# A change to a kernel

A Trainium2 kernel in Tile for eight cores. Each change is traced through the code before it is run; then its result is given, and at the end why.

## The inputs

From the reference program:

~~~python
kernel_name = 'mk_vit_tower_cls_d1_tok_img1024_r4_01a92c'
~~~

The reference program's inputs, by name, type and shape, before any split over the cores:

~~~text
x: bfloat16 [16, 96, 96, 3]
cls_tok: bfloat16 [1, 1, 256]
L0_tok_W_proj: bfloat16 [256, 768]
L0_tok_b_proj: bfloat16 [256]
L0_tok_pos_emb: bfloat16 [36, 256]
L0_attn_Wq: bfloat16 [256, 256]
L0_attn_Wk: bfloat16 [256, 256]
L0_attn_Wv: bfloat16 [256, 256]
L0_attn_Wo: bfloat16 [256, 256]
L0_attn_bo: bfloat16 [256]
L0_attn_betas: bfloat16 [1, 4, 1, 1]
L0_attn_mem: bfloat16 [4, 64, 64]
L0_attn_z: bfloat16 [4, 64, 1]
L0_ffn_ln_gamma: bfloat16 [256]
L0_ffn_ln_beta: bfloat16 [256]
L0_ffn_router_w: bfloat16 [8, 256]
L0_ffn_w12: bfloat16 [8, 2048, 256]
L0_ffn_w3: bfloat16 [8, 256, 1024]
~~~

## The kernel

This version passes the check below.

~~~python
from concourse import mybir
F32 = mybir.dt.float32
BF = mybir.dt.bfloat16
F32R = mybir.dt.float32r
ET = mybir.EngineType
ALU = mybir.AluOpType
ACTF = mybir.ActivationFunctionType
AX = mybir.AxisListType
T = 74
TP = 80
NR = 8
D = 256
CAP = 185
CW = 186
ST = (93, 92)
S0 = (0, 93)
NEG = -1.0e30
EPS = 1e-5
def input_shard_spec():
    e = ("core_a", "core_b", "hbm")
    return {
        "x": (e, None, None, None),
        "L0_ffn_w12": (e, None, None),
        "L0_ffn_w3": (e, None, None),
    }
def kernel(tc, ins, outs):
    nc = tc.nc
    V, A, P, G, SP = nc.vector, nc.scalar, nc.tensor, nc.gpsimd, nc.sync
    out = outs[0][:, :, :]
    ins = {k: v[tuple(slice(None) for _ in v.shape)] for k, v in ins.items()}
    with tc.sbuf_pool(name="const", bufs=1) as cp, tc.psum_pool(name="ptr", bufs=2) as ptr, \
            tc.psum_pool(name="pf", bufs=5) as pf, \
            tc.psum_pool(name="pw", bufs=1) as pwm, \
            tc.manual_schedule(engines={ET.PE, ET.Activation, ET.DVE}):
        def sb(shape, dt, name):
            return cp.tile(shape, dt, name=name)
        def pst(cols):
            return ptr.tile([128, cols], F32, name="tr")
        def psf(cols):
            return pf.tile([128, cols], F32, name="f")
        def pairs(ap):
            return ap.bitcast(F32)
        def asel(t_ap, pattern, op, fill, base, cm):
            G.affine_select(out=t_ap, in_=t_ap, pattern=pattern, compare_op=op, fill=fill, base=base,
                            channel_multiplier=cm)
        x = ins["x"]
        wp = sb([128, 2, 768], BF, "wp")
        wpv = ins["L0_tok_W_proj"].rearrange("(o p) d -> p o d", p=128)
        xp = sb([72, 768], BF, "xp")
        def xload(eng, j):
            eng.dma_start(out=xp[12 * j:12 * j + 12, :].rearrange("p (a f) -> p a f", a=16),
                          in_=x[:, :, 16 * j:16 * j + 16, :].rearrange("b (i a) q c -> (b i) a (q c)", a=16))
        def wload(key, name, pat="(o p) d -> p o d"):
            t = sb([128, 2, D], BF, name)
            SP.dma_start(out=t[:], in_=ins[key].rearrange(pat, **({"j": 2} if "j" in pat else {"p": 128})))
            return t
        zer = sb([128, 512], BF, "zer")
        idf = sb([128, 128], F32, "idf")
        idb = sb([128, 128], BF, "idb")
        amat = sb([128, D], BF, "amat")
        st1 = sb([T, 9], F32, "st1")
        st2 = sb([T, 9], F32, "st2")
        pt = [sb([128, 2, 37], F32, "pt%d" % c) for c in range(3)]
        sel = sb([128, 2, 37], BF, "sel")
        mw = sb([T, 452], BF, "mw")
        mask = mw[:, 0:4 * T].rearrange("p (h k) -> p h k", h=4)
        maskT = sb([T, 4, T], BF, "maskT")
        qz = sb([128, 2, 2, T], F32R, "qz")
        rz = sb([128, 2, T], F32, "rz")
        rb = sb([128, T], F32, "rb")
        nid = sb([T, T], F32, "nid")
        mzf = sb([128, 2, 130], F32, "mzf")
        mt = sb([128, 2, 64], BF, "mt")
        zt = sb([128, 2], BF, "zt")
        bom = sb([128, D + 16], BF, "bom")
        hbx = sb([T, 16], F32, "hbx")
        selb = sb([128, T], BF, "selb")
        vx = sb([T, 4, 66], F32R, "vx")
        tri = sb([128, 128], BF, "tri")
        trj = sb([128, 128], BF, "trj")
        iota = sb([128, CW], BF, "iota")
        rI = sb([128, 5, 129], BF, "rI")
        xf = sb([TP, D], BF, "xf")
        msk = sb([TP, 8], BF, "msk")
        wgt = sb([TP, 8], BF, "wgt")
        A.preload_act_table_set("natural_log_exp_and_others")
        V.memset(zer[:], 0.0)
        V.memset(idf[:], 0.0)
        V.memset(amat[:], 0.0)
        V.memset(sel[:], 0.0)
        V.memset(mw[:], 0.0)
        V.memset(maskT[:], 0.0)
        for c in range(3):
            V.memset(pt[c][:], 0.0)
        V.memset(bom[:], 0.0)
        V.memset(st1[:], 0.0)
        V.memset(st1[:, 8:9], D * EPS)
        V.memset(st2[:], 0.0)
        V.memset(st2[:, 8:9], D * EPS * EPS / (1.0 + EPS))
        V.memset(selb[:], 0.0)
        V.memset(selb[0:1, :], 1.0)
        V.memset(vx[:].bitcast(F32), 1.0)
        V.memset(rz[:], 0.0)
        V.memset(mzf[:], 0.0)
        V.memset(tri[:], 1.0)
        V.memset(trj[:], 1.0)
        V.memset(xf[:], 0.0)
        V.memset(msk[:], 0.0)
        V.memset(wgt[:], 0.0)
        gbb = [sb([128, 2], BF, "gbb%d" % i) for i in range(3)]
        betab = sb([128, 4], BF, "betab")
        with tc.manual_schedule(engines={ET.Pool, ET.SP}):
            xload(G, 4)
            xload(G, 5)
            asel(idf[:], [[-1, 128]], ALU.not_equal, 1.0, 0, 1)
            asel(sel[0:37], [[0, 2], [-1, 37]], ALU.not_equal, 1.0, 0, 1)
            asel(mask, [[0, 4], [-1, T]], ALU.is_ge, NEG, 0, 1)
            asel(sel[0:38], [[0, 2], [-1, 37]], ALU.is_ge, 1.0, 37000, -1000)
            asel(mask[:, :, 0:37], [[0, 4], [0, 37]], ALU.is_ge, NEG, 36, -1)
            asel(maskT[:], [[0, 4], [1, T]], ALU.is_ge, NEG, 0, -1)
            asel(maskT[:, :, 37:T], [[0, 4], [0, 37]], ALU.is_ge, NEG, -37, 1)
            G.dma_start(out=gbb[0][:], in_=ins["L0_ffn_ln_gamma"].rearrange("(p j) -> p j", j=2))
            SP.dma_start(out=wp[:], in_=wpv)
            for j in range(4):
                xload(SP, j)
            SP.dma_start(out=amat[1:37, :], in_=ins["L0_tok_pos_emb"])
            SP.dma_start(out=amat[0:1, :], in_=ins["cls_tok"].rearrange("a b d -> (a b) d"))
            SP.dma_start(out=amat[37:38, :], in_=ins["L0_tok_b_proj"].unsqueeze(0))
            wq = wload("L0_attn_Wq", "wq")
            wk = wload("L0_attn_Wk", "wk")
            rw = sb([NR, D], BF, "rw")
            SP.dma_start(out=rw[:], in_=ins["L0_ffn_router_w"])
            wv = wload("L0_attn_Wv", "wv")
            wo = wload("L0_attn_Wo", "wo", "(p j) d -> p j d")
            mem = ins["L0_attn_mem"].rearrange("(c q) d e -> q d c e", q=2)
            for q in range(2):
                SP.dma_start(out=mt[64 * q:64 * q + 64], in_=mem[q])
            SP.dma_start(out=zt[:], in_=ins["L0_attn_z"].rearrange("(c q) d o -> (q d) (c o)", q=2))
            SP.dma_start(out=bom[0:1, 0:D], in_=ins["L0_attn_bo"].unsqueeze(0))
            SP.dma_start(out=betab[:], in_=ins["L0_attn_betas"].rearrange("a h b c -> (a h b c)").partition_broadcast(128))
            w12 = sb([128, 2, 8, D], BF, "w12")
            w12v = ins["L0_ffn_w12"].rearrange("e (u p o) d -> p (e u) o d", u=2, p=128)
            SP.dma_start(out=w12[:, 0], in_=w12v[:, 0])
            for i, k in enumerate(("L0_ffn_ln_beta", "L0_attn_bo")):
                SP.dma_start(out=gbb[i + 1][:], in_=ins[k].rearrange("(p j) -> p j", j=2))
            SP.dma_start(out=w12[:, 1], in_=w12v[:, 1])
            w3 = sb([128, 2, 1024], BF, "w3")
            SP.dma_start(out=w3[:], in_=ins["L0_ffn_w3"].rearrange("e (o p) f -> p (e o) f", p=128))
            gcf = sb([128, 2, 2], F32, "gcf")
            asel(tri[:], [[1, 128]], ALU.is_gt, 0.0, 0, -1)
            asel(trj[:], [[1, 128]], ALU.is_ge, 0.0, 0, -1)
            G.iota(iota[:], [[1, CW]], base=0, channel_multiplier=0, allow_small_or_imprecise_dtypes=True)
            G.memset(iota[:, CAP:CW], -5.0)
            G.tensor_copy(out=gcf[:, 0, :], in_=gbb[0][:])
            G.tensor_copy(out=rI[:, :, 0:128], in_=idf[:].unsqueeze(1).to_broadcast([128, 5, 128]))
            for q in range(2):
                rows = slice(64 * q, 64 * q + 64)
                G.tensor_copy(out=mzf[rows, :, 64 * q:64 * q + 64], in_=mt[rows])
                G.tensor_copy(out=mzf[rows, :, 128 + q:129 + q], in_=zt[rows].unsqueeze(2))
        V.tensor_copy(out=idb[:], in_=idf[:])
        V.tensor_scalar(out=nid[:], in0=idf[0:T, 0:T], scalar1=-1.0, scalar2=None, op0=ALU.mult)
        idr = sb([T, T], F32R, "idr")
        G.tensor_copy(out=idr[:], in_=idf[0:T, 0:T])
        ge = sb([128, 8], F32, "ge")
        wm = pwm.tile([128, 512], F32, name="wm")
        def warm(n, cols=256):
            for _ in range(n):
                P.matmul(wm[:, 0:cols], lhsT=zer[:, 0:128], rhs=zer[:, 0:cols], start=True, stop=True)
        wpt = [sb([128, D], F32, "wpt%d" % c) for c in range(3)]
        pse = [pst(512), pst(512), psf(512)]
        hp = psf(512)
        P.matmul(hp[0:T, 0:D + 16], lhsT=zer[:, 0:T], rhs=zer[:, 0:D + 16], start=True, stop=False)
        warm(2 * 5)
        for c in range(3):
            for o in range(2):
                P.transpose(out=pse[c][:, o * 128:(o + 1) * 128], in_=pairs(wp[:, o, :])[:, c * 128:(c + 1) * 128], identity=idf[:])
            (A.copy if c else V.tensor_copy)(out=wpt[c][:], in_=pse[c][:, 0:256])
        xps = [psf(512), psf(512), psf(512)]
        for c in range(3):
            P.transpose(out=xps[c][:, 0:72], in_=pairs(xp[:])[:, c * 128:(c + 1) * 128], identity=idf[0:72, 0:72])
        for c in range(3):
            V.tensor_copy(out=pt[c][:, :, 1:37].rearrange("p b (i j) -> p b i j", j=6),
                          in_=xps[c][:, 0:72].rearrange("p (j b i) -> p b i j", j=6, b=2))
        lts = [pt[c][:].rearrange("p b n -> p (b n)").bitcast(BF).rearrange("p (n j) -> p n j", j=2) for c in range(3)]
        rts = [wpt[c][:].bitcast(BF).rearrange("p (n j) -> p n j", j=2) for c in range(3)]
        for c in range(3):
            lt, rt = lts[c], rts[c]
            for j in range(2):
                P.matmul(hp[0:T, 0:D], lhsT=lt[:, :, j], rhs=rt[:, :, j], start=False, stop=False)
        P.matmul(hp[0:T, 0:D], lhsT=sel[:].rearrange("p b n -> p (b n)"), rhs=amat[:], start=False, stop=True)
        def wT(name, extra=0):
            t = sb([128, D + extra], F32, name)
            return t, t[:].bitcast(BF).rearrange("p (n j) -> p n j", j=2)
        wqt, wqb = wT("wqt")
        wkt, wkb = wT("wkt")
        wvt, wvb = wT("wvt", 16)
        def wtr(src):
            ps = pst(512)
            for o in range(2):
                P.transpose(out=ps[:, o * 128:(o + 1) * 128], in_=pairs(src[:, o, :]), identity=idf[:])
            return ps
        mv1 = sb([T, 2], F32, "mv1")
        lv1 = sb([T, 1], F32, "lv1")
        r1 = sb([T, 1], F32, "r1")
        rwt = sb([128, 2, 8], BF, "rwt")
        rwg = sb([128, 2, 8], F32, "rwg")
        rwc = sb([128, 2, 8], F32, "rwc")
        V.bn_stats(out=st1[:, 0:6], in_=hp[0:T, 0:D])
        V.bn_aggr(out=mv1[:], in_=st1[:])
        sc = psf(512)
        P.matmul(sc[:, 0:452], lhsT=idb[0:T, :], rhs=mw[:], start=True, stop=True)
        for jd in range(2):
            hT1 = sc[:, 300 + jd * T:300 + (jd + 1) * T]
            for c in range(3):
                for j in range(2):
                    P.matmul(hT1, lhsT=rts[c][:, jd::2, j], rhs=lts[c][:, :, j], start=False, stop=False, skip_group_check=True)
            P.matmul(hT1, lhsT=amat[:, jd::2], rhs=sel[:].rearrange("p b n -> p (b n)"), start=False, stop=False, skip_group_check=True)
        pq = wtr(wq)
        prw = wm[:, 256:512]
        P.matmul(sc[:, 300:300 + 2 * T], lhsT=mv1[:, 0:1].to_broadcast([T, 128]), rhs=nid[:].unsqueeze(1).to_broadcast([T, 2, T]),
                 start=False, stop=True, skip_group_check=True)
        V.tensor_copy(out=wqt[:], in_=pq[:, 0:D])
        A.activation(out=lv1[:], in_=mv1[:, 1:2], func=ACTF.Ln)
        A.activation(out=r1[:], in_=lv1[:], func=ACTF.Exp, scale=-0.5)
        rp = wm[:, 384:384 + T]
        P.matmul(rp, lhsT=r1[:].to_broadcast([T, 128]), rhs=idf[0:T, 0:T], start=True, stop=True)
        pk = wtr(wk)
        xh = sb([128, 2, T], BF, "xh")
        xl = sb([128, 2, T], BF, "xl")
        xpsv = sc[:, 300:300 + 2 * T].rearrange("p (j n) -> p j n", j=2)
        A.copy(out=xh[:], in_=xpsv)
        A.copy(out=rb[:], in_=rp)
        A.copy(out=wkt[:], in_=pk[:, 0:D])
        V.tensor_tensor(out=xl[:], in0=xpsv, in1=xh[:], op=ALU.subtract)
        for q in range(2):
            V.tensor_copy(out=rz[64 * q:64 * q + 64, q, :], in_=rb[64 * q:64 * q + 64])
        wox = sb([128, 2, D + 16], F32R, "wox")
        sT = psf(512)
        qp = psf(512)
        kp = psf(512)
        for w, dst in ((wqb, qp), (wkb, kp)):
            for i, xx in enumerate((xh, xl)):
                for c in range(2):
                    for j in range(2):
                        P.matmul(dst[:, c * T:(c + 1) * T], lhsT=w[:, c * 128:(c + 1) * 128, j], rhs=xx[:, j, :],
                                 start=(i == 0 and c == 0 and j == 0), stop=(i == 1 and c == 1 and j == 1))
                if dst is qp and i == 0:
                    P.matmul(sT[0:T, 0:4 * T], lhsT=idb[0:T, 0:T], rhs=maskT[:].rearrange("p h k -> p (h k)"), start=True, stop=False)
                if dst is qp and i == 1:
                    for j in range(2):
                        P.matmul(prw[:, j * 8:j * 8 + 8], lhsT=rw[:, j::2], rhs=idb[0:8, 0:8], start=True, stop=True)
        pv = wtr(wv)
        A.copy(out=wvt[:, 0:D], in_=pv[:, 0:D])
        kT = sb([128, 2, T], F32R, "kT")
        eq = sb([128, 2, T], F32, "eq")
        qs = sb([128, 2, T], F32, "qs")
        qpv = qp[:, 0:2 * T].rearrange("p (c n) -> p c n", c=2)
        V.tensor_tensor(out=qz[:], in0=qpv.unsqueeze(1).to_broadcast([128, 2, 2, T]), in1=rz[:].unsqueeze(2).to_broadcast([128, 2, 2, T]), op=ALU.mult)
        V.tensor_tensor(out=kT[:], in0=kp[:, 0:2 * T].rearrange("p (c n) -> p c n", c=2), in1=rb[:].unsqueeze(1).to_broadcast([128, 2, T]), op=ALU.mult)
        pw = pst(512)
        pwv = pw[:].rearrange("p (c n j) -> p c n j", c=2, j=2)
        for c in range(2):
            for j in range(2):
                P.matmul(pwv[:, c, :, j], lhsT=wo[:, j, c * 128:(c + 1) * 128], rhs=idb[:], start=True, stop=True)
        V.tensor_tensor(out=qs[:], in0=qpv, in1=rb[:].unsqueeze(1).to_broadcast([128, 2, T]), op=ALU.mult)
        V.tensor_scalar(out=eq[:], in0=qs[:], scalar1=0.0, scalar2=None, op0=ALU.min)
        A.activation(out=eq[:], in_=eq[:], func=ACTF.Exp)
        A.activation(out=ge[:, 0:4], in_=betab[:], func=ACTF.Exp, scale=-1.0)
        A.activation(out=ge[:, 4:8], in_=betab[:], func=ACTF.Exp, scale=1.0)
        A.copy(out=wox[:, :, 0:D], in_=pw[:].rearrange("p (c n) -> p c n", c=2))
        for h in (0, 2, 1, 3):
            P.matmul(sc[0:T, h * T:(h + 1) * T], lhsT=qz[:, h % 2, h // 2, :], rhs=kT[:, h // 2, :], start=False, stop=True, skip_group_check=True)
        for h in (0, 2, 1, 3):
            P.matmul(sT[0:T, h * T:(h + 1) * T], lhsT=kT[:, h // 2, :], rhs=qz[:, h % 2, h // 2, :], start=False, stop=False)
        G.tensor_scalar(out=ge[:], in0=ge[:], scalar1=1.0, scalar2=1.0e30, op0=ALU.add, op1=ALU.min)
        G.tensor_copy(out=vx[:, :, 64:65], in_=ge[0:T, 4:8].unsqueeze(2))
        nm = sb([T, 4], BF, "nm")
        sq = sb([128, 2, T], F32, "sq")
        V.tensor_reduce(out=nm[:], in_=sc[0:T, 0:4 * T].rearrange("p (h k) -> p h k", h=4), axis=AX.X, op=ALU.max, negate=True)
        V.tensor_copy(out=rwt[:], in_=prw[:, 0:16].rearrange("p (j n) -> p j n", j=2))
        V.tensor_tensor(out=rwg[:], in0=rwt[:], in1=gbb[0][:].unsqueeze(2).to_broadcast([128, 2, 8]), op=ALU.mult)
        V.scalar_tensor_tensor(out=sq[:], in0=qs[:], scalar=0.0, in1=eq[:], op0=ALU.max, op1=ALU.add)
        vp = psf(512)
        for n, (xx, j) in enumerate(((xh, 0), (xh, 1), (xl, 0), (xl, 1))):
            P.matmul(vp[0:T, 0:D], lhsT=xx[:, j, :], rhs=wvb[:, 0:D, j], start=(n == 0), stop=(n == 3))
        for h in range(4):
            P.matmul(sT[0:T, h * T:(h + 1) * T], lhsT=nm[:, h:h + 1].to_broadcast([T, T]), rhs=idb[0:T, 0:T], start=False, stop=(h == 3))
        pm = prw[:, 16:24]
        for j in range(2):
            P.matmul(pm, lhsT=gbb[0][:, j:j + 1].to_broadcast([128, 128]), rhs=rwt[:, j, :], start=(j == 0), stop=(j == 1))
        pT = sb([T, 4, T], F32R, "pT")
        A.activation(out=pT[:], in_=sT[0:T, 0:4 * T].rearrange("p (h k) -> p h k", h=4), func=ACTF.Exp)
        V.tensor_scalar(out=vx[:, :, 0:64], in0=vp[0:T, 0:D].rearrange("p (h e) -> p h e", h=4), scalar1=r1[:], scalar2=None, op0=ALU.mult)
        V.scalar_tensor_tensor(out=rwc[:], in0=pm.unsqueeze(1).to_broadcast([128, 2, 8]), scalar=-1.0 / D, in1=rwg[:], op0=ALU.mult, op1=ALU.add)
        rhv = [wvb[:, D + 8 * t:D + 8 * t + 8, :].rearrange("p n j -> p j n") for t in range(2)]
        G.tensor_copy(out=rhv[0], in_=rwc[:])
        G.tensor_tensor(out=rhv[1], in0=rwc[:], in1=rhv[0], op=ALU.subtract)
        am = [psf(512), pst(512)]
        P.matmul(am[0][0:T, 0:130], lhsT=sq[:, 0, :], rhs=mzf[:, 0, :], start=True, stop=True)
        P.matmul(am[1][0:T, 0:130], lhsT=sq[:, 1, :], rhs=mzf[:, 1, :], start=True, stop=True)
        av = psf(512)
        avv = av[0:T, 0:264].rearrange("p (h e) -> p h e", h=4)
        for h in range(4):
            P.matmul(avv[:, h, :], lhsT=pT[:, h, :], rhs=vx[:, h, :], start=True, stop=True)
        for n, (xx, j) in enumerate(((xh, 0), (xh, 1), (xl, 0), (xl, 1))):
            P.matmul(vp[0:T, D:D + 16], lhsT=xx[:, j, :], rhs=wvb[:, D:D + 16, j], start=(n == 0), stop=(n == 3))
        pmt = prw[:, 64:80]
        for c in range(2):
            for n, (t, j) in enumerate(((0, 0), (0, 1), (1, 0), (1, 1))):
                P.matmul(pmt[:, c * 8:c * 8 + 8], lhsT=wo[:, j, c * 128:(c + 1) * 128], rhs=wvb[:, D + 8 * t:D + 8 * t + 8, j], start=(n == 0), stop=(n == 3))
        pmtv = pmt.rearrange("p (c n) -> p c n", c=2)
        pc = prw[0:T, 32:40]
        for j in range(2):
            P.matmul(pc, lhsT=gbb[1][:, j:j + 1].to_broadcast([128, T]), rhs=rwt[:, j, :], start=(j == 0), stop=(j == 1))
        cbc = sb([T, 8], F32, "cbc")
        den = sb([T, 2, 2], F32, "den")
        oa = [sb([T, 128], F32R, "oa%d" % c) for c in range(2)]
        for c in range(2):
            V.scalar_tensor_tensor(out=den[:, c, :], in0=am[c][0:T, 128:130], scalar=1e-6, in1=ge[0:T, 2 * c:2 * c + 2],
                                   op0=ALU.add, op1=ALU.mult)
        V.reciprocal(out=den[:], in_=den[:])
        for q in range(2):
            A.activation(out=oa[0][:, 64 * q:64 * q + 64], in_=am[0][0:T, 64 * q:64 * q + 64], func=ACTF.Copy, scale=den[:, 0, q:q + 1])
        w12t = [[sb([128, 4, 128], F32, "w12t%d%d" % (u, g)) for g in range(2)] for u in range(2)]
        def f12(u, g, late=0):
            ps = pst(512)
            def tr(o):
                P.transpose(out=ps[:, o * 128:(o + 1) * 128], in_=pairs(w12[:, u, 4 * g + o, :]), identity=idf[:])
            for o in range(4 - late):
                tr(o)
            def ev(eng, cs=slice(0, 512)):
                eng(out=w12t[u][g][:].rearrange("p o n -> p (o n)")[:, cs], in_=ps[:, cs])
            return (ev, tr) if late else ev
        w12b = [[w12t[u][g][:].bitcast(BF).rearrange("p o (n j) -> p o n j", j=2) for g in range(2)] for u in range(2)]
        w3t = [sb([128, 2, D], F32, "w3t%d" % g) for g in range(2)]
        w3v = [pairs(w3[:, o, :]).rearrange("p (n q) -> p q n", q=4) for o in range(2)]
        def f3(g):
            ps = psf(512)
            for c in range(2):
                for o in range(2):
                    P.transpose(out=ps[:, c * 256 + o * 128:c * 256 + (o + 1) * 128], in_=w3v[o][:, 2 * g + c, :], identity=idf[:])
            def ev(eng, cs=slice(0, 2)):
                eng(out=w3t[g][:, cs, :], in_=ps[:].rearrange("p (c n) -> p c n", c=2)[:, cs, :])
            return ev
        w3b = [w3t[g][:].bitcast(BF).rearrange("p c (n j) -> p c n j", j=2) for g in range(2)]
        rs = sb([T, 4], F32, "rs")
        oq = sb([T, 4, 64], F32R, "oq")
        V.reciprocal(out=rs[:], in_=avv[:, :, 64])
        for c in range(2):
            V.tensor_tensor(out=oq[:, 2 * c:2 * c + 2], in0=avv[:, 2 * c:2 * c + 2, 0:64], in1=rs[:, 2 * c:2 * c + 2].unsqueeze(2).to_broadcast([T, 2, 64]), op=ALU.mult)
        V.tensor_tensor(out=oa[1][:].rearrange("p (q e) -> p q e", q=2), in0=am[1][0:T, 0:128].rearrange("p (q e) -> p q e", q=2),
                        in1=den[:, 1, :].unsqueeze(2).to_broadcast([T, 2, 64]), op=ALU.mult)
        A.copy(out=wox[:, :, D:D + 8], in_=pmtv)
        V.tensor_tensor(out=wox[:, :, D + 8:D + 16], in0=pmtv, in1=wox[:, :, D:D + 8].bitcast(F32), op=ALU.subtract)
        V.tensor_copy(out=cbc[:], in_=pc)
        V.tensor_copy(out=hbx[:], in_=vp[0:T, D:D + 16])
        h2 = hp
        for j in range(2):
            P.matmul(h2[0:T, D:D + 16], lhsT=gbb[2][:, j:j + 1].to_broadcast([128, T]), rhs=wvb[:, D:D + 16, j], start=False, stop=True, skip_group_check=True)
        P.matmul(h2[0:T, 0:D + 16], lhsT=selb[:], rhs=bom[:], start=False, stop=True, skip_group_check=True)
        ot = psf(512)
        oT = sb([128, 2, T], F32R, "oT")
        oqf = oq[:].rearrange("p h e -> p (h e)")
        e0, tr0 = f12(0, 0, 3)
        for n, (src, c) in enumerate(((oqf[:, 0:128], 0), (oa[0][:], 0), (oqf[:, 128:256], 1), (oa[1][:], 1))):
            P.matmul(ot[:, c * T:(c + 1) * T], lhsT=src, rhs=idr[:], start=(n == 0), stop=(n == 3))
        for o in range(1, 4):
            tr0(o)
        A.copy(out=oT[:], in_=ot[:, 0:2 * T].rearrange("p (c n) -> p c n", c=2))
        P.matmul(h2[0:T, D:D + 16], lhsT=idf[0:T, 0:T], rhs=hbx[:], start=False, stop=True, skip_group_check=True)
        for c in range(2):
            P.matmul(h2[0:T, 0:D + 16], lhsT=oT[:, c, :], rhs=wox[:, c, :], start=False, stop=True, skip_group_check=True)
        e0(A.copy)
        e1 = f12(1, 0)
        e2 = f12(0, 1)
        mv2 = sb([T, 2], F32, "mv2")
        lv2 = sb([T, 1], F32, "lv2")
        r2 = sb([T, 1], F32, "r2")
        nmr = sb([T, 1], F32, "nmr")
        lr = sb([T, 8], F32, "lr")
        lg = sb([T, 8], F32, "lg")
        m8 = sb([T, 8], F32, "m8")
        V.bn_stats(out=st2[:, 0:6], in_=h2[0:T, 0:D])
        V.bn_aggr(out=mv2[:], in_=st2[:])
        A.activation(out=lv2[:], in_=mv2[:, 1:2], func=ACTF.Ln, scale=1.0 + EPS)
        A.activation(out=r2[:], in_=lv2[:], func=ACTF.Exp, scale=-0.5)
        e2(A.copy)
        V.tensor_reduce(out=lr[:], in_=h2[0:T, D:D + 16].rearrange("p (t n) -> p n t", t=2), axis=AX.X, op=ALU.add)
        e1(V.tensor_copy, slice(0, 256))
        V.scalar_tensor_tensor(out=lg[:], in0=lr[:], scalar=r2[:], in1=cbc[:, 0:8], op0=ALU.mult, op1=ALU.add)
        V.tensor_scalar(out=nmr[:], in0=mv2[:, 0:1], scalar1=r2[:], scalar2=-1.0, op0=ALU.mult, op1=ALU.mult)
        V.tensor_scalar(out=lg[:], in0=lg[:], scalar1=1.0e4, scalar2=-1.0e4, op0=ALU.min, op1=ALU.max)
        A.activation(out=xf[0:T, :], in_=h2[0:T, 0:D], func=ACTF.Identity, scale=r2[:], bias=nmr[:])
        V.max(out=m8[:], in_=lg[:])
        V.tensor_scalar(out=msk[0:T, :], in0=lg[:], scalar1=m8[:, 1:2], scalar2=None, op0=ALU.is_ge)
        dl = sb([T, 8], F32, "dl")
        ex = sb([T, 8], F32, "ex")
        me = sb([T, 8], F32, "me")
        ssum = sb([T, 1], F32, "ssum")
        V.tensor_scalar(out=dl[:], in0=lg[:], scalar1=m8[:, 0:1], scalar2=None, op0=ALU.subtract)
        e1(V.tensor_copy, slice(256, 512))
        A.activation(out=ex[:], in_=dl[:], func=ACTF.Exp)
        A.preload_act_table(ACTF.Silu)
        V.tensor_copy(out=gcf[:, 1, :], in_=gbb[1][:])
        V.scalar_tensor_tensor(out=me[:], in0=lg[:], scalar=m8[:, 1:2], in1=ex[:], op0=ALU.is_ge, op1=ALU.mult, accum_out=ssum[:])
        V.tensor_scalar(out=ssum[:], in0=ssum[:], scalar1=1e-12, scalar2=None, op0=ALU.add)
        xall = sb([128, 5, D], BF, "xall")
        rall = sb([128, 5], BF, "rall")
        wall = sb([128, 5], BF, "wall")
        con = [sb([128, NR, T], BF, "con%d" % h) for h in range(2)]
        rcv = [sb([128, NR, T], BF, "rcv%d" % h) for h in range(2)]
        fin = [sb([T, 128], BF, "fin%d" % h) for h in range(2)]
        fall = sb([T, NR, D], BF, "fall")
        with tc.collective(replica_groups=[list(range(8))],
                           shared_outs=[xall[:], rall[:], wall[:], rcv[0][:], rcv[1][:], fall[:]], sems=7) as cc:
            s0, s1, s2, s3, s4, s5, s6 = cc.sems
            cc.remote_dma_broadcast_einops(rall[:], msk[:], remote_sem=s1, rearrange="R (p c) S -> S (R p) c", sizes={"c": 5})
            cc.remote_dma_broadcast_einops(xall[:], xf[:], remote_sem=s0, repeat="R (p c) f -> S (R p) c f", sizes={"c": 5})
            V.reciprocal(out=ssum[:], in_=ssum[:])
            V.tensor_scalar(out=wgt[0:T, :], in0=me[:], scalar1=ssum[:], scalar2=None, op0=ALU.mult)
            cc.remote_dma_broadcast_einops(wall[:], wgt[:], remote_sem=s5, rearrange="R (p c) S -> S (R p) c", sizes={"c": 5})
            e3 = f12(1, 1)
            e5 = f3(1)
            warm(2, 256)
            e3(A.copy)
            e5(A.copy)
            cc.wait_inc(s1, 16, acquire=[rall[:]])
            pp = wm[:, 500:505]
            for c in range(4, -1, -1):
                P.matmul(pp[:, 0:c + 1], lhsT=tri[:], rhs=rall[:, c:c + 1].to_broadcast([128, c + 1]), start=(c == 4), stop=False)
                if c < 4:
                    P.matmul(pp[:, c + 1:5], lhsT=trj[:], rhs=rall[:, c:c + 1].to_broadcast([128, 4 - c]), start=False, stop=(c == 0))
            posm = sb([128, 5], F32, "posm")
            S = [sb([128, CW], BF, "S%d" % r) for r in range(5)]
            V.scalar_tensor_tensor(out=posm[:], in0=rall[:], scalar=-1000.0, in1=pp[:, 0:5], op0=ALU.mult, op1=ALU.add)
            xg = [psf(512), psf(512)]
            e4 = f3(0)
            warm(0, 128)
            for r in range(5):
                V.tensor_scalar(out=S[r][:], in0=iota[:], scalar1=posm[:, r:r + 1], scalar2=1000.0, op0=ALU.subtract, op1=ALU.is_equal)
                if r == 0:
                    cc.wait_inc(s0, 16, acquire=[xall[:]])
                    cc.wait_inc(s5, 16, acquire=[wall[:]])
                for j in range(2):
                    P.matmul(xg[j][:, 0:CW], lhsT=xall[:, r, j::2], rhs=S[r][:], start=(r == 0), stop=(r == 4))
            G.tensor_copy(out=rI[:, :, 128:129], in_=wall[:].unsqueeze(2))
            xgs = sb([128, 2, CW], BF, "xgs")
            V.tensor_scalar(out=xgs[:, 0, :], in0=xg[0][:, 0:CW], scalar1=gcf[:, 0, 0:1], scalar2=gcf[:, 1, 0:1], op0=ALU.mult, op1=ALU.add)
            A.activation(out=xgs[:, 1, :], in_=xg[1][:, 0:CW], func=ACTF.Identity, scale=gcf[:, 0, 1:2], bias=gcf[:, 1, 1:2])
            hT = [sb([128, 2, CW], BF, "hT%d" % c) for c in range(4)]
            sg = [sb([128, 2, CW], F32, "sg%d" % c) for c in range(4)]
            PT = [sb([ST[s], NR, TP], BF, "PT%d" % s) for s in range(2)]
            def gu(c):
                gp, up = psf(512), (psf, pst, pst, psf)[c](512)
                for dst, u in ((gp, 0), (up, 1)):
                    for k in range(2):
                        for j in range(2):
                            o = 2 * c + k
                            P.matmul(dst[:, k * CW:(k + 1) * CW], lhsT=w12b[u][o // 4][:, o % 4, :, j], rhs=xgs[:, j, :], start=(j == 0), stop=(j == 1))
                A.activation(out=sg[c][:].rearrange("p k n -> p (k n)"), in_=gp[:, 0:2 * CW], func=ACTF.Silu)
                V.tensor_tensor(out=hT[c][:].rearrange("p k n -> p (k n)"), in0=up[:, 0:2 * CW],
                                in1=sg[c][:].rearrange("p k n -> p (k n)"), op=ALU.mult)
            wp8 = [sb([ST[s], 5], F32, "wp8%d" % s) for s in range(2)]
            ws = [sb([ST[s], 1], F32, "ws%d" % s) for s in range(2)]
            def ptt(s, g):
                pb = wm if s and g else (psf if s else pst)(512)
                c0, m = 3 * g, 3 - g
                pv = pb[0:ST[s], 0:129 * m].rearrange("p (c n) -> p c n", c=m)
                for c in range(m):
                    P.matmul(pv[:, c, :], lhsT=S[c0 + c][:, S0[s]:S0[s] + ST[s]], rhs=rI[:, c0 + c, :], start=True, stop=True)
                cpy = A.copy if s else V.tensor_copy
                cpy(out=PT[s][:].rearrange("p r (n c) -> p c r n", c=5)[:, c0:c0 + m],
                    in_=pv[:, :, 0:128].rearrange("p c (r n) -> p c r n", r=NR))
                cpy(out=wp8[s][:, c0:c0 + m].unsqueeze(2), in_=pv[:, :, 128:129])
            for s in range(2):
                for g in range(2):
                    ptt(s, g)
            gu(0)
            e4(A.copy, slice(0, 1))
            gu(1)
            e4(A.copy, slice(1, 2))
            gu(2)
            gu(3)
            h2s = sb([T, D], F32, "h2s")
            A.copy(out=h2s[:], in_=h2[0:T, 0:D])
            for s in range(2):
                V.tensor_reduce(out=ws[s][:], in_=wp8[s][:], axis=AX.X, op=ALU.add)
            ysb = [[sb([ST[s], 128], BF, "ysb%d%d" % (h, s)) for s in range(2)] for h in range(2)]
            yp = [[psf(512), psf(512)] for h in range(2)]
            ny = [[0, 0], [0, 0]]
            def ymm(h, s, c):
                for k in range(2):
                    P.matmul(yp[h][s][0:ST[s], 0:128], lhsT=hT[c][:, k, S0[s]:S0[s] + ST[s]], rhs=w3b[c // 2][:, c % 2, h * 128:h * 128 + 128, k],
                             start=(ny[h][s] == 0), stop=(ny[h][s] == 7))
                    ny[h][s] += 1
            for c in range(3):
                for s in range(2):
                    ymm(0, s, c)
            ymm(1, 0, 0)
            ymm(1, 1, 0)
            ymm(0, 0, 3)
            ymm(0, 1, 3)
            for c in range(1, 4):
                for s in range(2):
                    ymm(1, s, c)
            for h in range(2):
                for s in range(2):
                    if s:
                        A.activation(out=ysb[h][s][:], in_=yp[h][s][0:ST[s], 0:128], func=ACTF.Copy, scale=ws[s][:])
                    else:
                        V.tensor_scalar(out=ysb[h][s][:], in0=yp[h][s][0:ST[s], 0:128], scalar1=ws[s][:], scalar2=None, op0=ALU.mult)
            for h in range(2):
                ops = [pst(512), pst(512)] if h else [psf(512), wm]
                for g in range(2):
                    for s in range(2):
                        P.matmul(ops[g][:, 0:4 * T], lhsT=ysb[h][s][:], rhs=PT[s][:, 4 * g:4 * g + 4, 0:T], start=(s == 0), stop=(s == 1))
                    (A.copy if g else V.tensor_copy)(out=con[h][:, 4 * g:4 * g + 4, :].rearrange("p r n -> p (r n)"), in_=ops[g][:, 0:4 * T])
            for h in range(2):
                cc.remote_dma_broadcast_einops(rcv[h][:], con[h][:], remote_sem=(s2, s3)[h], rearrange="R p S n -> S p R n")
            warm(4, 256)
            for h in range(2):
                fp = psf(512)
                cc.wait_inc((s2, s3)[h], 16, acquire=[rcv[h][:]])
                for r in range(NR):
                    P.matmul(fp[0:T, 0:128], lhsT=rcv[h][:, r, :], rhs=idb[:], start=(r == 0), stop=(r == NR - 1))
                V.tensor_tensor(out=fin[h][:], in0=fp[0:T, 0:128], in1=h2s[:, h * 128:(h + 1) * 128], op=ALU.add)
                cc.remote_dma_broadcast_einops(fall[:, :, h * 128:(h + 1) * 128], fin[h][:], remote_sem=(s4, s6)[h], repeat="R p f -> S p R f")
            cc.wait_inc(s4, 16, acquire=[fall[:]])
            cc.wait_inc(s6, 16, acquire=[fall[:]])
        SP.dma_start(out=out.rearrange("b t d -> (b t) d").rearrange("(r p) d -> p r d", p=T), in_=fall[:])
~~~

## The check

Each version is built for the chip and then run in the instruction-level simulator with its race detector on. The run must end, and the outputs must be finite and agree with the reference within bounds. A version can fail by a data race, a semaphore race, a deadlock, NaN or inf, wrong values, a read of memory that it has not written, or a refusal by the build. The simulator fills memory that was never written with NaN and refuses most reads of bytes that still belong to an earlier tile. Tile gives a tile its slot at its first write; tiles of one tag take their slots in the order in which the code first writes them, while other ready work may be reordered; a deadlock over slots is found when the kernel is built.

## Change 1, to the kernel above

~~~diff
--- before.py
+++ after.py
@@ -256,7 +256,8 @@
         qs = sb([128, 2, T], F32, "qs")
         qpv = qp[:, 0:2 * T].rearrange("p (c n) -> p c n", c=2)
         V.tensor_tensor(out=qz[:], in0=qpv.unsqueeze(1).to_broadcast([128, 2, 2, T]), in1=rz[:].unsqueeze(2).to_broadcast([128, 2, 2, T]), op=ALU.mult)
-        V.tensor_tensor(out=kT[:], in0=kp[:, 0:2 * T].rearrange("p (c n) -> p c n", c=2), in1=rb[:].unsqueeze(1).to_broadcast([128, 2, T]), op=ALU.mult)
+        for c in range(2):
+            V.tensor_tensor(out=kT[:, c, :], in0=kp[:, c * T:(c + 1) * T], in1=rb[:], op=ALU.mult)
         pw = pst(512)
         pwv = pw[:].rearrange("p (c n j) -> p c n j", c=2, j=2)
         for c in range(2):
@@ -268,40 +269,39 @@
         A.activation(out=ge[:, 0:4], in_=betab[:], func=ACTF.Exp, scale=-1.0)
         A.activation(out=ge[:, 4:8], in_=betab[:], func=ACTF.Exp, scale=1.0)
         A.copy(out=wox[:, :, 0:D], in_=pw[:].rearrange("p (c n) -> p c n", c=2))
-        for h in (0, 2, 1, 3):
+        for h in range(4):
             P.matmul(sc[0:T, h * T:(h + 1) * T], lhsT=qz[:, h % 2, h // 2, :], rhs=kT[:, h // 2, :], start=False, stop=True, skip_group_check=True)
-        for h in (0, 2, 1, 3):
+        for h in range(4):
             P.matmul(sT[0:T, h * T:(h + 1) * T], lhsT=kT[:, h // 2, :], rhs=qz[:, h % 2, h // 2, :], start=False, stop=False)
         G.tensor_scalar(out=ge[:], in0=ge[:], scalar1=1.0, scalar2=1.0e30, op0=ALU.add, op1=ALU.min)
         G.tensor_copy(out=vx[:, :, 64:65], in_=ge[0:T, 4:8].unsqueeze(2))
         nm = sb([T, 4], BF, "nm")
         sq = sb([128, 2, T], F32, "sq")
         V.tensor_reduce(out=nm[:], in_=sc[0:T, 0:4 * T].rearrange("p (h k) -> p h k", h=4), axis=AX.X, op=ALU.max, negate=True)
+        V.scalar_tensor_tensor(out=sq[:], in0=qs[:], scalar=0.0, in1=eq[:], op0=ALU.max, op1=ALU.add)
         V.tensor_copy(out=rwt[:], in_=prw[:, 0:16].rearrange("p (j n) -> p j n", j=2))
-        V.tensor_tensor(out=rwg[:], in0=rwt[:], in1=gbb[0][:].unsqueeze(2).to_broadcast([128, 2, 8]), op=ALU.mult)
-        V.scalar_tensor_tensor(out=sq[:], in0=qs[:], scalar=0.0, in1=eq[:], op0=ALU.max, op1=ALU.add)
         vp = psf(512)
-        for n, (xx, j) in enumerate(((xh, 0), (xh, 1), (xl, 0), (xl, 1))):
+        def vmm(n):
+            xx, j = ((xh, 0), (xh, 1), (xl, 0), (xl, 1))[n]
             P.matmul(vp[0:T, 0:D], lhsT=xx[:, j, :], rhs=wvb[:, 0:D, j], start=(n == 0), stop=(n == 3))
+        for n in range(3):
+            vmm(n)
         for h in range(4):
             P.matmul(sT[0:T, h * T:(h + 1) * T], lhsT=nm[:, h:h + 1].to_broadcast([T, T]), rhs=idb[0:T, 0:T], start=False, stop=(h == 3))
+        vmm(3)
+        pT = sb([T, 4, T], F32R, "pT")
+        A.activation(out=pT[:], in_=sT[0:T, 0:4 * T].rearrange("p (h k) -> p h k", h=4), func=ACTF.Exp)
+        V.tensor_scalar(out=vx[:, :, 0:64], in0=vp[0:T, 0:D].rearrange("p (h e) -> p h e", h=4), scalar1=r1[:], scalar2=None, op0=ALU.mult)
+        am = [psf(512), pst(512)]
+        P.matmul(am[0][0:T, 0:130], lhsT=sq[:, 0, :], rhs=mzf[:, 0, :], start=True, stop=True)
         pm = prw[:, 16:24]
         for j in range(2):
             P.matmul(pm, lhsT=gbb[0][:, j:j + 1].to_broadcast([128, 128]), rhs=rwt[:, j, :], start=(j == 0), stop=(j == 1))
-        pT = sb([T, 4, T], F32R, "pT")
-        A.activation(out=pT[:], in_=sT[0:T, 0:4 * T].rearrange("p (h k) -> p h k", h=4), func=ACTF.Exp)
-        V.tensor_scalar(out=vx[:, :, 0:64], in0=vp[0:T, 0:D].rearrange("p (h e) -> p h e", h=4), scalar1=r1[:], scalar2=None, op0=ALU.mult)
-        V.scalar_tensor_tensor(out=rwc[:], in0=pm.unsqueeze(1).to_broadcast([128, 2, 8]), scalar=-1.0 / D, in1=rwg[:], op0=ALU.mult, op1=ALU.add)
-        rhv = [wvb[:, D + 8 * t:D + 8 * t + 8, :].rearrange("p n j -> p j n") for t in range(2)]
-        G.tensor_copy(out=rhv[0], in_=rwc[:])
-        G.tensor_tensor(out=rhv[1], in0=rwc[:], in1=rhv[0], op=ALU.subtract)
-        am = [psf(512), pst(512)]
-        P.matmul(am[0][0:T, 0:130], lhsT=sq[:, 0, :], rhs=mzf[:, 0, :], start=True, stop=True)
-        P.matmul(am[1][0:T, 0:130], lhsT=sq[:, 1, :], rhs=mzf[:, 1, :], start=True, stop=True)
         av = psf(512)
         avv = av[0:T, 0:264].rearrange("p (h e) -> p h e", h=4)
         for h in range(4):
             P.matmul(avv[:, h, :], lhsT=pT[:, h, :], rhs=vx[:, h, :], start=True, stop=True)
+        P.matmul(am[1][0:T, 0:130], lhsT=sq[:, 1, :], rhs=mzf[:, 1, :], start=True, stop=True)
         for n, (xx, j) in enumerate(((xh, 0), (xh, 1), (xl, 0), (xl, 1))):
             P.matmul(vp[0:T, D:D + 16], lhsT=xx[:, j, :], rhs=wvb[:, D:D + 16, j], start=(n == 0), stop=(n == 3))
         pmt = prw[:, 64:80]
@@ -309,16 +309,14 @@
             for n, (t, j) in enumerate(((0, 0), (0, 1), (1, 0), (1, 1))):
                 P.matmul(pmt[:, c * 8:c * 8 + 8], lhsT=wo[:, j, c * 128:(c + 1) * 128], rhs=wvb[:, D + 8 * t:D + 8 * t + 8, j], start=(n == 0), stop=(n == 3))
         pmtv = pmt.rearrange("p (c n) -> p c n", c=2)
-        pc = prw[0:T, 32:40]
-        for j in range(2):
-            P.matmul(pc, lhsT=gbb[1][:, j:j + 1].to_broadcast([128, T]), rhs=rwt[:, j, :], start=(j == 0), stop=(j == 1))
         cbc = sb([T, 8], F32, "cbc")
         den = sb([T, 2, 2], F32, "den")
         oa = [sb([T, 128], F32R, "oa%d" % c) for c in range(2)]
-        for c in range(2):
+        def dn(c):
             V.scalar_tensor_tensor(out=den[:, c, :], in0=am[c][0:T, 128:130], scalar=1e-6, in1=ge[0:T, 2 * c:2 * c + 2],
                                    op0=ALU.add, op1=ALU.mult)
-        V.reciprocal(out=den[:], in_=den[:])
+        dn(0)
+        V.reciprocal(out=den[:, 0, :], in_=den[:, 0, :])
         for q in range(2):
             A.activation(out=oa[0][:, 64 * q:64 * q + 64], in_=am[0][0:T, 64 * q:64 * q + 64], func=ACTF.Copy, scale=den[:, 0, q:q + 1])
         w12t = [[sb([128, 4, 128], F32, "w12t%d%d" % (u, g)) for g in range(2)] for u in range(2)]
@@ -346,13 +344,14 @@
         rs = sb([T, 4], F32, "rs")
         oq = sb([T, 4, 64], F32R, "oq")
         V.reciprocal(out=rs[:], in_=avv[:, :, 64])
-        for c in range(2):
-            V.tensor_tensor(out=oq[:, 2 * c:2 * c + 2], in0=avv[:, 2 * c:2 * c + 2, 0:64], in1=rs[:, 2 * c:2 * c + 2].unsqueeze(2).to_broadcast([T, 2, 64]), op=ALU.mult)
+        dn(1)
+        V.tensor_tensor(out=oq[:, 0:2], in0=avv[:, 0:2, 0:64], in1=rs[:, 0:2].unsqueeze(2).to_broadcast([T, 2, 64]), op=ALU.mult)
+        V.reciprocal(out=den[:, 1, :], in_=den[:, 1, :])
+        V.tensor_tensor(out=oq[:, 2:4], in0=avv[:, 2:4, 0:64], in1=rs[:, 2:4].unsqueeze(2).to_broadcast([T, 2, 64]), op=ALU.mult)
         V.tensor_tensor(out=oa[1][:].rearrange("p (q e) -> p q e", q=2), in0=am[1][0:T, 0:128].rearrange("p (q e) -> p q e", q=2),
                         in1=den[:, 1, :].unsqueeze(2).to_broadcast([T, 2, 64]), op=ALU.mult)
         A.copy(out=wox[:, :, D:D + 8], in_=pmtv)
         V.tensor_tensor(out=wox[:, :, D + 8:D + 16], in0=pmtv, in1=wox[:, :, D:D + 8].bitcast(F32), op=ALU.subtract)
-        V.tensor_copy(out=cbc[:], in_=pc)
         V.tensor_copy(out=hbx[:], in_=vp[0:T, D:D + 16])
         h2 = hp
         for j in range(2):
@@ -370,6 +369,14 @@
         P.matmul(h2[0:T, D:D + 16], lhsT=idf[0:T, 0:T], rhs=hbx[:], start=False, stop=True, skip_group_check=True)
         for c in range(2):
             P.matmul(h2[0:T, 0:D + 16], lhsT=oT[:, c, :], rhs=wox[:, c, :], start=False, stop=True, skip_group_check=True)
+        pc = prw[0:T, 32:40]
+        for j in range(2):
+            P.matmul(pc, lhsT=gbb[1][:, j:j + 1].to_broadcast([128, T]), rhs=rwt[:, j, :], start=(j == 0), stop=(j == 1))
+        V.tensor_tensor(out=rwg[:], in0=rwt[:], in1=gbb[0][:].unsqueeze(2).to_broadcast([128, 2, 8]), op=ALU.mult)
+        V.scalar_tensor_tensor(out=rwc[:], in0=pm.unsqueeze(1).to_broadcast([128, 2, 8]), scalar=-1.0 / D, in1=rwg[:], op0=ALU.mult, op1=ALU.add)
+        rhv = [wvb[:, D + 8 * t:D + 8 * t + 8, :].rearrange("p n j -> p j n") for t in range(2)]
+        G.tensor_copy(out=rhv[0], in_=rwc[:])
+        G.tensor_tensor(out=rhv[1], in0=rwc[:], in1=rhv[0], op=ALU.subtract)
         e0(A.copy)
         e1 = f12(1, 0)
         e2 = f12(0, 1)
@@ -385,6 +392,7 @@
         A.activation(out=lv2[:], in_=mv2[:, 1:2], func=ACTF.Ln, scale=1.0 + EPS)
         A.activation(out=r2[:], in_=lv2[:], func=ACTF.Exp, scale=-0.5)
         e2(A.copy)
+        V.tensor_copy(out=cbc[:], in_=pc)
         V.tensor_reduce(out=lr[:], in_=h2[0:T, D:D + 16].rearrange("p (t n) -> p n t", t=2), axis=AX.X, op=ALU.add)
         e1(V.tensor_copy, slice(0, 256))
         V.scalar_tensor_tensor(out=lg[:], in0=lr[:], scalar=r2[:], in1=cbc[:, 0:8], op0=ALU.mult, op1=ALU.add)
~~~

### Trace

1. The hunks, in the diff's order.
- The `kT` multiply becomes two per-chunk multiplies (`kp` bank, `rb`, `kT`).
- The score matmul order becomes `range(4)` (`sc`, `sT`).
- `sq` moves ahead of `rwt`; `rwg` leaves this spot.
- `vp` goes through `vmm(n)`: three before the `nm` matmuls and the fourth after.
- `pT`, `vx` and `am[0]` move ahead of `pm`.
- `rwc`, `rhv` and the two `G.` writes leave this spot.
- `am[1]` moves behind the four `avv` matmuls.
- `pc` leaves this spot.
- `den` is split into `dn(0)` and `dn(1)`, each with its own reciprocal.
- `oq` is unrolled, with the second reciprocal between its two multiplies.
- `cbc` leaves this spot.
- After the `oT` matmuls into `h2`, `pc`, `rwg`, `rwc`, `rhv` and the two `G.` writes reappear.
- `cbc` reappears before `lr`.

2. `kT` split. `kp[:, c * T:(c + 1) * T]` is [128, 74] and `rb[:]` is [128, 74]. The output `kT[:, c, :]` is [128, 74]. c=0 covers columns 0:74 and c=1 covers 74:148, together the old 0:148. Each multiply has one PSUM and one SBUF tensor input, which the Vector engine allows. All of `kT` is written before the first score matmul.

3. Score order. Each of h = 0, 1, 2, 3 touches its own columns h*74:(h+1)*74 of `sc` and `sT`. All use `start=False` over columns that the mask matmul already wrote. For `sc` the mask wrote 0:452 with `start=True`, so its bits are set on those columns. Order among disjoint columns changes no sum.

4. `vmm`. n=0 starts the group with (`xh`, 0), n=1 is (`xh`, 1), n=2 is (`xl`, 0), and after the four `nm` matmuls n=3 is (`xl`, 1) with stop. Could the interleaved `sT` matmuls disturb the open group? By the Trainium skill's PSUM page a `first_mm` clears one bank's bits. `sT` is another bank, and those matmuls carry `start=False` anyway. `vx` reads `vp` after `vmm(3)` in the code. The group is intact.

5. PSUM slots. Tag `f` has 5 slots. `hp`, `sc`, `sT`, `qp` and `kp` fill them when `vp` is first written. `vp` and then `am[0]` can take the banks of `qp` (last read by `qs`) and `kp` (last read by the `kT` multiplies). `av` can take `sc` after `nm`, and `ot` can take `sT` after `pT`. The order of first writes, `vp`, `am[0]`, `av`, `ot`, is as before. Tag `tr`: `am[1]` follows `pw` and can take the bank of `pv`, whose reader is the copy into `wvt[:, 0:D]`. Moving `am[1]` behind `av` adds no wait on something later, because `pT` and `vx` do not need `am[1]`. No cycle appears.

6. `pm` and `rwt`. `rwt` is written by the Vector engine from `prw[:, 0:16]` before the code reaches `pm`. `pm` sits in `wm` columns 272:280 and is now read by `rwc` much later. Do other matmuls in `wm` overwrite it first? `pmt` is at `prw` 64:80, which is 320:336. `pc` is at `prw` 32:40, which is 288:296. All are disjoint from 272:280. A `start=True` there clears bits and not data, so the `pm` values survive.

7. `rhv`, the largest move. The bytes are `wvt` columns 256:272, since `rhv = [wvb[:, D + 8 * t:D + 8 * t + 8, :]...]`. `wT("wvt", 16)` gives a [128, 272] F32 tile. Who writes columns 256:272? `A.copy(out=wvt[:, 0:D], in_=pv[:, 0:D])` writes columns 0:256 only. No memset of `wvt` exists among the memsets at the top. The only other writers are `G.tensor_copy(out=rhv[0], ...)`, for columns 256:264, and `G.tensor_tensor(out=rhv[1], ...)`, for 264:272.

8. Who reads those columns, and where do the reads now stand?
- `P.matmul(vp[0:T, D:D + 16], ..., rhs=wvb[:, D:D + 16, j], ...)`, directly after `am[1]`.
- `P.matmul(pmt[:, c * 8:c * 8 + 8], ..., rhs=wvb[:, D + 8 * t:D + 8 * t + 8, j], ...)`, eight times.
- `P.matmul(h2[0:T, D:D + 16], ..., rhs=wvb[:, D:D + 16, j], ...)`, twice.

None of the three was moved past the `G.` writes. Those writes now follow the two `oT` matmuls into `h2`.

9. Could scheduling put the writes first? PE issues in code order under `tc.manual_schedule(engines={ET.PE, ...})`. Pool is outside that list here, but dependencies come from the traced access order. The reads are traced before the writes, so this is a write-after-read: the Pool copy must wait for the matmuls. In addition, `rwg` and `rwc` stand in the Vector engine's manual order after `hbx`, whose input is the first of these matmuls' output. No schedule puts the writes first.

10. First trip of the `vp[0:T, 256:272]` group, n=0: lhsT is `xh[:, 0, :]`, and rhs is 16 bf16 columns of `wvt` 256:272 with j=0, on 128 partitions. None of these bytes was written. `wvt` is made once, in the `const` pool under its own name, and no loop runs around these lines, so no earlier loop turn has filled them. n=3 reads the j=1 halves, equally unwritten. The contents are NaN fill, which would pass through `hbx`, `wox[:, :, D:D + 16]`, `h2`, `lr` and `lg`.

11. `den`. `dn(0)` reads `am[0]` before its reciprocal, and `oa[0]` uses `den[:, 0, ...]` only. `dn(1)` and its reciprocal precede the `oa[1]` multiply. Every half is written before its use.

12. `pc` and `cbc`. `pc` is written before `V.tensor_copy(out=cbc[:], in_=pc)`, and `lg` reads `cbc` afterwards. The matmuls into `wm` before that use other columns. This move is sound.

13. Weighing. The `kT`, score, `vmm`, `den`, `pc` and `cbc` moves hold. The move of `rwc` and `rhv` leaves the router columns of `wvt` unwritten at three sets of matmuls, on every schedule. The first met is the `vp[0:T, D:D + 16]` group. NaN further on would be only its consequence, so the forecast is a read of memory never written, with NaN as the nearest other label.

Verdict before the run: it reads memory that it has not written, or goes out of bounds (chance of passing: 2 in 100).

### Result

The version read memory that it had not written, or went out of bounds.

~~~text
concourse.bass_interp.WorkerFailure: Worker process crashed during simulation: 1 (exit code 1), 2 (exit code 1), 3 (exit code 1), 4 (exit code 1), 5 (exit code 1), 6 (exit code 1), 7 (exit code 1), 8 (exit code 1)
Worker 1 raised RuntimeError: Attempt to read data for sbuf tensor wvt_288 (id: 57) accessed memory that's uninitialized
(The other workers' errors are in this exception's `raised`, and on stderr.)
~~~

## Trying a fix

Steps 7, 8 and 10 found this fault. The message's `wvt_288` is the kernel's `wvt`, and its uninitialized bytes are the router columns 256:272 that those steps name; workers 1 to 8 run the same code. The fill has to precede the `vp[0:T, D:D + 16]` group.

~~~diff
--- before.py
+++ after.py
@@ -303,4 +303,9 @@
             P.matmul(avv[:, h, :], lhsT=pT[:, h, :], rhs=vx[:, h, :], start=True, stop=True)
         P.matmul(am[1][0:T, 0:130], lhsT=sq[:, 1, :], rhs=mzf[:, 1, :], start=True, stop=True)
+        V.tensor_tensor(out=rwg[:], in0=rwt[:], in1=gbb[0][:].unsqueeze(2).to_broadcast([128, 2, 8]), op=ALU.mult)
+        V.scalar_tensor_tensor(out=rwc[:], in0=pm.unsqueeze(1).to_broadcast([128, 2, 8]), scalar=-1.0 / D, in1=rwg[:], op0=ALU.mult, op1=ALU.add)
+        rhv = [wvb[:, D + 8 * t:D + 8 * t + 8, :].rearrange("p n j -> p j n") for t in range(2)]
+        G.tensor_copy(out=rhv[0], in_=rwc[:])
+        G.tensor_tensor(out=rhv[1], in0=rwc[:], in1=rhv[0], op=ALU.subtract)
         for n, (xx, j) in enumerate(((xh, 0), (xh, 1), (xl, 0), (xl, 1))):
             P.matmul(vp[0:T, D:D + 16], lhsT=xx[:, j, :], rhs=wvb[:, D:D + 16, j], start=(n == 0), stop=(n == 3))
@@ -373,9 +378,4 @@
         for j in range(2):
             P.matmul(pc, lhsT=gbb[1][:, j:j + 1].to_broadcast([128, T]), rhs=rwt[:, j, :], start=(j == 0), stop=(j == 1))
-        V.tensor_tensor(out=rwg[:], in0=rwt[:], in1=gbb[0][:].unsqueeze(2).to_broadcast([128, 2, 8]), op=ALU.mult)
-        V.scalar_tensor_tensor(out=rwc[:], in0=pm.unsqueeze(1).to_broadcast([128, 2, 8]), scalar=-1.0 / D, in1=rwg[:], op0=ALU.mult, op1=ALU.add)
-        rhv = [wvb[:, D + 8 * t:D + 8 * t + 8, :].rearrange("p n j -> p j n") for t in range(2)]
-        G.tensor_copy(out=rhv[0], in_=rwc[:])
-        G.tensor_tensor(out=rhv[1], in0=rwc[:], in1=rhv[0], op=ALU.subtract)
         e0(A.copy)
         e1 = f12(1, 0)
~~~

Both `rhv` halves are now written before all three sets of readers, so Tile makes the matmuls wait for the two Pool writes. `rwc` needs only `pm` and `rwt`, both earlier in code, so the manual orders of the Vector and Tensor engines form no cycle. No tile or slot is added. The remaining risk is a second fault in the other moves, such as the late `pc` or the split `den`; their reads and writes look ordered. Chance of passing: 94 in 100.

The patched version passed the check.

The run confirms that filling the router columns before their readers passes the check; the patched version was not run on a chip. This cures the fault. It gives up placing the router writes behind the `oT` matmuls, though they stay behind `am[1]`. The block could stand anywhere between `pm` and the first reader. The forecast's "needs only `pm` and `rwt`" is false: `rwc` also takes `in1=rwg[:]`, which reads `gbb[0]`. No hunk was run alone.

## Why change 1 failed

The deciding rule comes from the check: a version can fail by a read of memory that it has not written, as these matmuls' reads of `wvt` are refused here, and the copy into `wvt[:, 0:D]` does not cover the columns behind it. Before change 1 both `G.` writes stood ahead of the `am` matmuls, so Tile made every later reader wait for them.

A chip would be harmed (not run): TensorE multiplies whatever those bytes hold, and that reaches the router logits through `hbx`, `wox` and `lr`.

The trace in hindsight. The forecast was right. Step 7 decided it, by listing every writer of `wvt` columns 256:272; steps 8 and 9 placed all three sets of readers ahead of those writes and ruled out a schedule that reverses them. The result settles that unwritten bytes of `wvt` were read. It names neither the columns nor the matmul, so step 10's first reader stays likely. The patched version keeps the `kT`, score, `vmm`, `den`, `pc` and `cbc` moves, which supports steps 2 to 5, 11 and 12 in the simulator. It puts `rwc` back ahead of `pmt` and `pc`, so it does not test step 6's claim that `pm` survives them; that claim rests on the disjoint columns.

To carry over. When a change moves the code that fills the extra columns of a wider tile, list every reader of exactly those columns, through each view of the tile, and check that each still follows the fill. A copy into the tile's other columns does not cover them.
